# Layer 1 message sums: some blocks moved to paired float32r matmuls, with the weighting and the final add shared among ScalarE, VectorE and GpSimd

A Trainium2 kernel in raw Bass, reviewed for correctness before it was run.

## The reference

~~~python
import numpy as np
import jax
import jax.numpy as jnp
def _softmax(x, axis=-1):
    return jax.nn.softmax(x, axis=axis)
def _gelu(x):
    return jax.nn.gelu(x, approximate=True)
def _silu(x):
    return jax.nn.silu(x)
def _sigmoid(x):
    return jax.nn.sigmoid(x)
def _layernorm(x, axis=-1, eps=1e-05):
    m = jnp.mean(x, axis=axis, keepdims=True)
    v = jnp.var(x, axis=axis, keepdims=True)
    return (x - m) / jnp.sqrt(v + eps)
def _scatter_add(tgt, idx, src, axis=0):
    return tgt.at[idx].add(src)
def _segment_sum(src, seg, n):
    return jax.ops.segment_sum(src, seg, n)
kernel_name = 'mk_gnn_resnorm_d2_gnn_r8_074746'
def setup_inputs(seed: int=0):
    np.random.seed(seed)
    _w = jnp.asarray
    def _rec_inputs():
        import jax
        import jax.numpy as jnp
        _gk = jax.random.key(seed)
        x = -0.0006008 + 1.001 * jax.random.normal(jax.random.fold_in(_gk, 1), (6250, 128), jnp.float32)
        src = jax.random.randint(jax.random.fold_in(_gk, 2), (200000,), 0, 6250, jnp.int32)
        dst = jax.random.randint(jax.random.fold_in(_gk, 3), (200000,), 0, 6250, jnp.int32)
        _o = jnp.argsort(dst, stable=True)
        src = src[_o]
        dst = dst[_o]
        return (x, src, dst)
    x, src, dst = _rec_inputs()
    def _L0_gnn_setup():
        import jax, jax.numpy as jnp
        import numpy as np
        N_NODES = 2500
        N_EDGES = 80000
        CHANNEL = 128
        LEAKY_ALPHA = 0.2
        key = jax.random.key(seed)
        k_h, k_w, k_a, k_s, k_d = jax.random.split(key, 5)
        C = CHANNEL
        h = jax.random.normal(k_h, (N_NODES, C), dtype=jnp.float32)
        w = jax.random.normal(k_w, (2 * C, C), dtype=jnp.float32) * np.sqrt(2.0 / (3 * C))
        a = jax.random.normal(k_a, (C, 1), dtype=jnp.float32) * np.sqrt(2.0 / (C + 1))
        src = jax.random.randint(k_s, (N_EDGES,), 0, N_NODES, dtype=jnp.int32)
        dst = jax.random.randint(k_d, (N_EDGES,), 0, N_NODES, dtype=jnp.int32)
        return {'h': h, 'w': w, 'a': a, 'src': src, 'dst': dst}
    _L0_gnn_all = _L0_gnn_setup()
    _L0_gnn_in = {k: v for k, v in _L0_gnn_all.items() if k in ('w', 'a')}
    del _L0_gnn_all
    def _L1_gnn_setup():
        import jax, jax.numpy as jnp
        import numpy as np
        N = 12500
        E = 200000
        IN_DIM = 128
        HEADS = 4
        OUT_DIM = 32
        ALPHA = 0.2
        EPS = 1e-08
        key = jax.random.key(seed)
        k1, k2, k3, k4, k5, k6 = jax.random.split(key, 6)
        x = jax.random.normal(k1, (N, IN_DIM), dtype=jnp.float32)
        edge_index = jax.random.randint(k2, (2, E), 0, N, dtype=jnp.int64)
        W = jax.random.normal(k3, (IN_DIM, HEADS * OUT_DIM), dtype=jnp.float32) * (2.0 / IN_DIM) ** 0.5
        A_left = jax.random.normal(k4, (HEADS, OUT_DIM, 1), dtype=jnp.float32) * (2.0 / OUT_DIM) ** 0.5
        A_right = jax.random.normal(k5, (HEADS, OUT_DIM, 1), dtype=jnp.float32) * (2.0 / OUT_DIM) ** 0.5
        residual_projection = jax.random.normal(k6, (IN_DIM, HEADS * OUT_DIM), dtype=jnp.float32) * (2.0 / IN_DIM) ** 0.5
        return {'x': x, 'edge_index': edge_index, 'W': W, 'A_left': A_left, 'A_right': A_right, 'residual_projection': residual_projection}
    _L1_gnn_all = _L1_gnn_setup()
    _L1_gnn_in = {k: v for k, v in _L1_gnn_all.items() if k in ('W', 'A_left', 'A_right', 'residual_projection')}
    del _L1_gnn_all
    return {'x': x, 'src': src, 'dst': dst, 'L0_gnn_w': _L0_gnn_in['w'], 'L0_gnn_a': _L0_gnn_in['a'], 'L1_gnn_W': _L1_gnn_in['W'], 'L1_gnn_A_left': _L1_gnn_in['A_left'], 'L1_gnn_A_right': _L1_gnn_in['A_right'], 'L1_gnn_residual_projection': _L1_gnn_in['residual_projection']}
def reference(x, src, dst, L0_gnn_w, L0_gnn_a, L1_gnn_W, L1_gnn_A_left, L1_gnn_A_right, L1_gnn_residual_projection):
    import jax
    import jax.numpy as jnp
    def _L0_gnn_ref(h, w, a, src, dst):
        import jax, jax.numpy as jnp
        import numpy as np
        N_NODES = 2500
        N_EDGES = 80000
        CHANNEL = 128
        LEAKY_ALPHA = 0.2
        N = h.shape[0]
        hi = h[src]
        hj = h[dst]
        hij = jnp.concatenate([hi, hj], axis=-1)
        e = jnp.matmul(jax.nn.leaky_relu(jnp.matmul(hij, w), LEAKY_ALPHA), a)
        exp_e = jnp.exp(e)
        denom = jax.ops.segment_sum(exp_e, src, num_segments=N)
        att = exp_e / denom[src]
        out = jax.ops.segment_sum(hi * att, dst, num_segments=N)
        return out
    def _L1_gnn_ref(x, edge_index, W, A_left, A_right, residual_projection):
        import jax, jax.numpy as jnp
        import numpy as np
        N = 12500
        E = 200000
        IN_DIM = 128
        HEADS = 4
        OUT_DIM = 32
        ALPHA = 0.2
        EPS = 1e-08
        n = x.shape[0]
        H = jnp.matmul(x, W).reshape(n, HEADS, OUT_DIM).transpose(1, 0, 2)
        H_s = jnp.einsum('hnd,hd->hn', H, A_left[..., 0])
        H_t = jnp.einsum('hnd,hd->hn', H, A_right[..., 0])
        src = edge_index[0]
        tgt = edge_index[1]
        s = H_s[:, src] + H_t[:, tgt]
        s = jnp.where(s >= 0, s, ALPHA * s)
        s = jnp.exp(s - jnp.max(s))
        denom = jnp.zeros((HEADS, n), dtype=s.dtype).at[:, src].add(s)
        alpha = s / (denom[:, src] + EPS)
        H_sf = H[:, tgt]
        agg = jnp.zeros((HEADS, n, OUT_DIM), dtype=H.dtype).at[:, src].add(alpha[..., None] * H_sf)
        agg = agg + jnp.matmul(x, residual_projection).reshape(n, HEADS, OUT_DIM).transpose(1, 0, 2)
        res = agg.transpose(1, 0, 2).reshape(n, HEADS * OUT_DIM)
        return jax.nn.elu(res)
    edge_index = jnp.stack([src, dst])
    x = _layernorm(x + _L0_gnn_ref(x, L0_gnn_w, L0_gnn_a, src, dst), axis=-1)
    x = _layernorm(x + _L1_gnn_ref(x, edge_index, L1_gnn_W, L1_gnn_A_left, L1_gnn_A_right, L1_gnn_residual_projection), axis=-1)
    return x
_drawn_inputs = setup_inputs
def setup_inputs(seed=0):
    import zlib
    import numpy as np
    out = dict(_drawn_inputs(seed))
    spreads = {}
    factors = {}
    for name, (base, spread) in spreads.items():
        noise = np.random.default_rng([zlib.crc32(name.encode()), seed]).standard_normal(out[name].shape)
        drawn = base * np.exp(spread * noise) if base else spread * noise
        out[name] = jnp.asarray(drawn.astype(out[name].dtype))
    for name, factor in factors.items():
        out[name] = (out[name] * factor).astype(out[name].dtype)
    return out
~~~

## The kernel before

This version passed the check below.

Parts that the change does not touch are left out, as marked.

~~~python
from contextlib import ExitStack
import concourse.bass as bass
from concourse import mybir
F32 = mybir.dt.float32
BF16 = mybir.dt.bfloat16
I32 = mybir.dt.int32
U32 = mybir.dt.uint32
ALU = mybir.AluOpType
ACT = mybir.ActivationFunctionType
AX = mybir.AxisListType
RMAX = bass.bass_isa.ReduceOp.max
P = 128
C = 128
HEADS = 4
D = C // HEADS
ALPHA = 0.2
LN_EPS = 1e-5
SM_EPS = 1e-8
NEVER = -1e30
LIMIT = 80.0
ENGINES = mybir.ALL_ENGINES
EP = 125
CZ = C + 2
W_T = 36
WIN = P * W_T
STEP = 16
class Stage(ExitStack):
# ... lines 28 to 30 left out
    def semaphore(self, name):
        self.semaphores.append(self.nc.alloc_semaphore(name))
# ... lines 33 to 60 left out
def place_windows(nc, k, dst):
    E = dst.shape[0]
    T, NS = E // EP, E // EP // STEP
    NW = k.NW
    with Stage(nc) as ctx:
        def sb(name, shape, dt=F32):
            return ctx.enter_context(nc.sbuf_tensor(name, shape, dt))
# ... lines 68 to 73 left out
        psum = ctx.enter_context(nc.psum_tensor("win_psum", [P, NW], F32))
        s = {n: ctx.semaphore("win_" + n) for n in ("loaded", "chain", "counted", "summed")}
# ... lines 76 to 95 left out
def project_parts(nc, k, tag, X, weights, cols, NB, parts, plain):
    width = weights.shape[1]
    with Stage(nc) as ctx:
        def sb(name, shape, dt=F32):
            return ctx.enter_context(nc.sbuf_tensor(f"{tag}_{name}", shape, dt))
        def pair(name):
            return [ctx.semaphore(f"{tag}_{name}{h}") for h in range(2)]
        xb, xt, rest = sb("block", [P, 2, C]), sb("turned", [P, 2, C]), sb("rest", [P, 2, cols])
        tps = ctx.enter_context(nc.psum_tensor(f"{tag}_tps", [P, 2, 512], F32))
        prod = ctx.enter_context(nc.psum_tensor(f"{tag}_prod", [P, 2, 512], F32))
# ... lines 106 to 114 left out
        LAST = NB // 2 - 1
# ... lines 116 to 187 left out
NBK = 49
PAIRS = 25
SCORE_COLS = 32
GX = 7
R_BYTES = 4 * P
CHUNK = 7
def bin_windows(nc, k, PQ, rows, wide_rows, src_rows, X, src, dst):
    NB, RING, E = NBK, 3, dst.shape[0]
    LANE_G, BLK_G, SUB_B, SUB_T, SPREADS = 8, 7, 4, 3, 4
    SAME = 37 * W_T
    with Stage(nc) as ctx:
        def sb(name, shape, dt=F32):
            return ctx.enter_context(nc.sbuf_tensor(f"bin_{name}", shape, dt))
        def ps(name, shape, dt=F32):
            return ctx.enter_context(nc.psum_tensor(f"bin_{name}", shape, dt))
        s = {n: ctx.semaphore("bin_" + n) for n in (
# ... lines 204 to 206 left out
        stored = [ctx.semaphore(f"bin_stored{h}") for h in range(2)]
        read = [ctx.semaphore(f"bin_read{h}") for h in range(2)]
# ... lines 209 to 474 left out
def score_edges(nc, k, PQ, rows, e0, den_out):
    NB, PER = NBK, 13
    R = PAIRS * PER
# ... lines 478 to 485 left out
    with Stage(nc) as ctx:
        def sb(name, shape, dt=F32):
            return ctx.enter_context(nc.sbuf_tensor(f"sc_{name}", shape, dt))
        def ps(name, shape, dt=F32):
            return ctx.enter_context(nc.psum_tensor(f"sc_{name}", shape, dt))
        s = {n: ctx.semaphore("sc_" + n) for n in (
            "const", "chain", "hot", "away", "late_hot", "z", "positive", "leaky", "dotted", "kept", "turned", "exp", "parts", "staged", "lane_hot", "added", "opened",
            "closed")}
        loaded = [ctx.semaphore(f"sc_loaded{h}") for h in range(2)]
# ... lines 495 to 514 left out
        EARLY = 3
# ... lines 516 to 522 left out
        DEN = 14
        with nc.Block() as block:
# ... lines 525 to 543 left out
            def _(dve):
# ... lines 545 to 562 left out
                def split(pair):
                    n0 = 2 * pair
                    if pair >= 2:
                        dve.wait_ge(s["added"], (pair - 1) * DEN)
                    dve.wait_ge(s["exp"], pair + 1)
                    nw = 2 if pair < PAIRS - 1 else 1
# ... lines 569 to 571 left out
                def lane_hot(pair, i):
                    c = pair * DEN + i
                    o, b0 = den_items(pair)[i]
                    if c >= 3:
                        dve.wait_ge(s["added"], c - 2)
                    if i == 0:
                        dve.wait_ge(s["staged"], pair + 1)
# ... lines 579 to 599 left out
            def _(pe):
# ... lines 601 to 638 left out
                def add(pair, i):
# ... lines 640 to 644 left out
                    for b in range(GX):
                        at = 3 * (b0 + b)
                        ins = nc.tensor.matmul(nps[:, at:at + 3], ohs[:, c % 3, b, :], ep[:, pair % 2, o, b0 + b, :],
                                               start=False, stop=False, skip_group_check=True)
                    ins.then_inc(s["added"], 1)
                pe.wait_ge(s["const"], 1)
                nc.tensor.matmul(nps[:, 0:3 * NB], k.ident_b[:], zeros[:], start=True, stop=False).then_inc(s["opened"], 1)
                for r in range(R + 2 * PER + 1):
                    if r < R:
# ... lines 654 to 663 left out
                    if step == 6 and 1 <= pair <= PAIRS:
                        turn(pair - 1)
                nc.tensor.matmul(nps[:, 0:3 * NB], k.ident_b[:], zeros[:], start=False, stop=True).then_inc(s["closed"], 1)
            @block.scalar
            def _(act):
                def make(r):
# ... lines 670 to 679 left out
                    nc.scalar.activation(hot[:, r % 2, EARLY, :, 0:nw, :], away[:, :, 0:nw, :], ACT.Relu,
                                         bias=k.one_col[:, 0:1], scale=-1.0).then_inc(s["late_hot"], 1)
                def positive(r):
                    pair, step, b0, w, nw = of(r)
# ... lines 684 to 688 left out
                    y = zl[:, g % 2, step % 2].rearrange("p (b n l) -> p b n l", n=2, l=P)[:, 0:w, 0:nw, :]
                    nc.scalar.activation(y, z, ACT.Relu, scale=1.0 - ALPHA).then_inc(s["positive"], 1)
                def keep(pair):
                    act.wait_ge(s["dotted"], (pair + 1) * 7)
                    if pair >= 1:
                        act.wait_ge(s["turned"], pair)
                    nc.scalar.copy(dots[:], dps[:, pair % 2, :]).then_inc(s["kept"], 1)
                def exponent(pair):
                    act.wait_ge(s["turned"], pair + 1)
# ... lines 698 to 730 left out
def scaled_parts(nc, k, X, den, xs, parts):
    NB = NBK
    with Stage(nc) as ctx:
        s = {n: ctx.semaphore("xs_" + n) for n in ("chain", "scaled", "high", "rest", "middle")}
        rden = ctx.enter_context(nc.sbuf_tensor("xs_rden", [P, k.NI], F32))
        def chunk(c):
            return slice(c * GX, (c + 1) * GX)
        with nc.Block() as block:
            @block.vector
            def _(dve):
# ... lines 741 to 746 left out
                for c in range(NB // GX):
                    dve.wait_ge(s["high"], c + 1)
                    nc.vector.tensor_tensor(xs[:, chunk(c), :], xs[:, chunk(c), :], parts[:, chunk(c), 0, :], ALU.subtract
                                            ).then_inc(s["rest"], 1)
# ... lines 751 to 754 left out
            def _(act):
                for c in range(NB // GX):
                    act.wait_ge(s["scaled"], c + 1)
                    nc.scalar.copy(parts[:, chunk(c), 0, :], xs[:, chunk(c), :]).then_inc(s["high"], 1)
                for c in range(NB // GX):
                    act.wait_ge(s["rest"], c + 1)
                    nc.scalar.copy(parts[:, chunk(c), 1, :], xs[:, chunk(c), :]).then_inc(s["middle"], 1)
def layer0_sums(nc, k, parts, src_rows, e0, S):
    NB, PER = NBK, NBK // GX
    R = NB * PER
    RING, LOADS, SPLIT = 3, 4, 4
    F32R = mybir.dt.float32r
    with Stage(nc) as ctx:
        def sb(name, shape, dt=F32):
            return ctx.enter_context(nc.sbuf_tensor(f"l0_{name}", shape, dt))
        def ps(name, shape, dt=F32):
            return ctx.enter_context(nc.psum_tensor(f"l0_{name}", shape, dt))
        s = {n: ctx.semaphore("l0_" + n) for n in (
            "hot", "staged", "lane", "lane_wide", "gathered", "messages", "late_messages", "high", "low", "added", "taken")}
        loaded = [ctx.semaphore(f"l0_loaded{h}") for h in range(LOADS)]
# ... lines 775 to 781 left out
        with nc.Block() as block:
# ... lines 783 to 791 left out
            def _(dve):
# ... lines 793 to 798 left out
                def weigh(t):
                    n, g = divmod(t, PER)
                    dve.wait_ge(s["gathered"], t + 1)
                    if t >= 2:
                        dve.wait_ge(s["low"], t - 1)
                    nc.vector.tensor_tensor(msg[:, t % 2, 0:SPLIT], gps[:, t % 2, 0:SPLIT * P].rearrange("p (i c) -> p i c", i=SPLIT),
                                            e0[:, n, g * GX:g * GX + SPLIT].unsqueeze(2).to_broadcast([P, SPLIT, C]), ALU.mult
                                            ).then_inc(s["messages"], 1)
                def take_low(t):
                    dve.wait_ge(s["high"], t + 1)
                    nc.vector.tensor_tensor(halves[:, t % 2, :, 1, :], msg[:, t % 2, 0:SPLIT], halves[:, t % 2, :, 0, :], ALU.subtract
                                            ).then_inc(s["low"], 1)
                def take(n):
                    dve.wait_ge(s["added"], (n + 1) * PER)
                    nc.vector.tensor_reduce(S[:, n, :], acc[:, n % 2, 0:2 * C].rearrange("p (q c) -> p c q", q=2), AX.X, ALU.add
                                            ).then_inc(s["taken"], 1)
                def find_lanes(t):
                    n, g = divmod(t, PER)
                    if t >= 2:
                        dve.wait_ge(s["lane_wide"], t - 1)
                    if g == 0:
                        dve.wait_ge(s["staged"], n + 1)
                    compare_lanes(nc, k, lane[:, t % 2], lane_pairs[:, n % 2, g * GX:(g + 1) * GX, :]).then_inc(s["lane"], 1)
                nc.vector.memset(S[:, NB:, :], 0.0)
                for t in range(-2, R):
# ... lines 824 to 835 left out
            def _(pe):
                def gather(t):
                    n, g = divmod(t, PER)
                    pe.wait_ge(s["hot"], t + 1)
                    if t >= 2:
                        pe.wait_ge(s["messages"], t - 1)
                        pe.wait_ge(s["late_messages"], t - 1)
                    for i in range(GX):
# ... lines 844 to 847 left out
                def add_up(t):
                    n, g = divmod(t, PER)
                    pe.wait_ge(s["late_messages"], t + 1)
                    pe.wait_ge(s["lane_wide"], t + 1)
                    if g == 0 and n >= 2:
                        pe.wait_ge(s["taken"], n - 1)
                    for i in range(SPLIT, GX):
                        nc.tensor.matmul(acc[:, n % 2, 0:C], lane_wide[:, t % 2, i, :].bitcast(F32), msg[:, t % 2, i, :],
                                         start=(g == 0 and i == SPLIT), stop=False, skip_group_check=True)
                    pe.wait_ge(s["low"], t + 1)
                    for i in range(SPLIT):
                        last = g == PER - 1 and i == SPLIT - 1
                        ins = nc.tensor.matmul(acc[:, n % 2, 0:2 * C], lane_wide[:, t % 2, i, :],
                                               halves[:, t % 2, i].rearrange("p h c -> p (h c)"), start=False, stop=last,
                                               skip_group_check=True)
                    ins.then_inc(s["added"], 1)
                for t in range(-1, R):
                    if t + 1 < R:
# ... lines 866 to 869 left out
            def _(act):
                def widen(t):
                    act.wait_ge(s["lane"], t + 1)
                    if t >= 2:
                        act.wait_ge(s["added"], t - 1)
                    nc.scalar.copy(lane_wide[:, t % 2], lane[:, t % 2]).then_inc(s["lane_wide"], 1)
                def weigh_late(t):
                    n, g = divmod(t, PER)
                    act.wait_ge(s["gathered"], t + 1)
                    if t >= 2:
                        act.wait_ge(s["added"], t - 1)
                    for i in range(SPLIT, GX):
                        b = g * GX + i
                        ins = nc.scalar.activation(msg[:, t % 2, i, :], gps[:, t % 2, i * P:(i + 1) * P], ACT.Copy,
                                                   scale=e0[:, n, b:b + 1])
                    ins.then_inc(s["late_messages"], 1)
                def take_high(t):
                    act.wait_ge(s["messages"], t + 1)
                    nc.scalar.copy(halves[:, t % 2, :, 0, :], msg[:, t % 2, 0:SPLIT]).then_inc(s["high"], 1)
                def stage(n):
                    if n >= 2:
                        act.wait_ge(s["lane"], (n - 1) * PER)
                    nc.scalar.copy(lane_pairs[:, n % 2], k.SL[:, 1, n, 0:NB].unsqueeze(2).to_broadcast([P, NB, 2])
                                   ).then_inc(s["staged"], 1)
# ... lines 894 to 901 left out
                        stage(t // PER + 1)
def layer1(nc, k, hp, wide_rows, spare, S, den4):
    NB, PER, AHEAD = NBK, NBK // GX, 9
    R = NB * PER
    RING, LOADS = AHEAD + 2, 3
    CW, HP, FIRST = C + HEADS, 3 * HEADS, 28
    with Stage(nc) as ctx:
        def sb(name, shape, dt=F32):
            return ctx.enter_context(nc.sbuf_tensor(f"l1_{name}", shape, dt))
        def ps(name, shape, dt=F32):
            return ctx.enter_context(nc.psum_tensor(f"l1_{name}", shape, dt))
        s = {n: ctx.semaphore("l1_" + n) for n in (
            "chain", "const", "hot", "scored", "read", "top", "all", "negated", "exp", "staged", "lane", "lane_wide", "gathered",
            "messages", "weights", "added", "taken")}
        loaded = [ctx.semaphore(f"l1_loaded{h}") for h in range(LOADS)]
        got = sb("got", [P, LOADS, 2, GX * P], BF16)
        hot = sb("onehot", [P, RING + 2, GX, P], BF16)
        src_hot, dst_hot = hot[:, 0:2], hot[:, 2:]
        win, absent = sb("lane_pairs", [P, 2, NB, 2], BF16), sb("absent", [P, NB])
        parts, score, weight = sb("score_parts", [P, NB, HEADS]), sb("score", [P, 2, NB, HEADS]), sb("weight", [P, 2, NB, HEADS])
        top, neg = sb("top", [P, 2]), sb("negated", [P, 2])
        lane, lane_wide = sb("lane", [P, 2, GX, P], BF16), sb("lane_wide", [P, 2, GX, P])
        msg = spare[:, 0:2 * GX * CW].rearrange("p (h i c) -> p h i c", h=2, c=CW)
        gps = ps("gathered", [P, 2, 1024])
        sps = ps("scores", [P, 2, 512])
        acc = ps("acc", [P, 2, 512])
        with nc.Block() as block:
            @block.sync
# ... lines 930 to 938 left out
            def _(dve):
# ... lines 940 to 971 left out
                def weigh(t):
                    b, g = divmod(t, PER)
                    dve.wait_ge(s["gathered"], t + 1)
                    if g == 0:
                        dve.wait_ge(s["exp"], b + 1)
                    if t >= 2:
                        dve.wait_ge(s["added"], t - 1)
                    nc.vector.tensor_tensor(
                        msg[:, t % 2, :, 0:C].rearrange("p i (e d) -> p i e d", e=HEADS),
                        gps[:, t % 2, 0:GX * P].rearrange("p (i e d) -> p i e d", i=GX, e=HEADS),
                        weight[:, b % 2, g * GX:(g + 1) * GX, :].unsqueeze(3).to_broadcast([P, GX, HEADS, D]), ALU.mult
                    ).then_inc(s["messages"], 1)
                def find_lanes(t):
                    b, g = divmod(t, PER)
                    dve.wait_ge(s["staged"], b + 1)
                    if t >= 2:
                        dve.wait_ge(s["lane_wide"], t - 1)
                    compare_lanes(nc, k, lane[:, t % 2], win[:, b % 2, g * GX:(g + 1) * GX, :]).then_inc(s["lane"], 1)
                nc.vector.memset(S[:, NB:, :], 0.0)
                nc.vector.memset(den4[:, NB:, :], 1.0)
# ... lines 992 to 997 left out
                    if t >= 0:
                        weigh(t)
                    if 0 <= t + 1 < R:
                        find_lanes(t + 1)
                    if (t + 1) % PER == 0 and 0 <= (t + 1) // PER < NB:
                        negate((t + 1) // PER)
            @block.gpsimd
            def _(pool):
                pool.wait_ge(s["const"], 1)
                for b in range(NB):
                    pool.wait_ge(s["top"], b + 1)
                    nc.gpsimd.partition_all_reduce(k.m_all[:, b:b + 1], top[:, b % 2:b % 2 + 1], P, RMAX).then_inc(s["all"], 1)
            @block.tensor
            def _(pe):
                def add_scores(u):
                    b, g = divmod(u, PER)
                    pe.wait_ge(s["hot"], u + 1)
                    if g == 0 and b >= 1:
                        pe.wait_ge(s["read"], b)
# ... lines 1017 to 1020 left out
                        nc.tensor.matmul(o, dst_hot[:, u % RING, i, :], hp[:, n, :, C + HEADS:C + 2 * HEADS], start=True, stop=False)
                        ins = nc.tensor.matmul(o, src_hot[:, u % 2, i, :], hp[:, b, :, C:C + HEADS], start=False, stop=True)
                    ins.then_inc(s["scored"], 1)
                def gather(t):
                    b, g = divmod(t, PER)
                    if t >= 2:
                        pe.wait_ge(s["messages"], t - 1)
                    for i in range(GX):
                        for q in range(3):
                            ins = nc.tensor.matmul(gps[:, t % 2, i * P:(i + 1) * P], dst_hot[:, t % RING, i, :],
                                                   hp[:, g * GX + i, q, 0:C], start=(q == 0), stop=(q == 2))
                    ins.then_inc(s["gathered"], 1)
                def add_up(t):
                    b, g = divmod(t, PER)
                    pe.wait_ge(s["messages"], t + 1)
                    pe.wait_ge(s["weights"], t + 1)
                    pe.wait_ge(s["lane_wide"], t + 1)
                    if g == 0 and b >= 2:
                        pe.wait_ge(s["taken"], b - 1)
                    for i in range(GX):
                        n = g * GX + i
                        ins = nc.tensor.matmul(acc[:, b % 2, 0:CW], lane_wide[:, t % 2, i, :], msg[:, t % 2, i, :], start=(n == 0),
                                               stop=(n == NB - 1))
                    ins.then_inc(s["added"], 1)
                for t in range(-AHEAD, R):
                    if t + AHEAD < R:
                        add_scores(t + AHEAD)
                    if 0 <= t + 1 < R:
                        gather(t + 1)
# ... lines 1050 to 1052 left out
            def _(act):
                def stage(b):
                    if b >= 2:
                        act.wait_ge(s["lane"], (b - 1) * PER)
                        act.wait_ge(s["top"], b - 1)
                    nc.scalar.copy(win[:, b % 2], k.SL[:, 0, 0:NB, b].unsqueeze(2).to_broadcast([P, NB, 2])).then_inc(s["staged"], 1)
                def exponent(b):
                    act.wait_ge(s["negated"], b + 1)
                    if b >= 2:
                        act.wait_ge(s["messages"], (b - 1) * PER)
                        act.wait_ge(s["weights"], (b - 1) * PER)
                    nc.scalar.activation(weight[:, b % 2], score[:, b % 2], ACT.Exp, bias=neg[:, b % 2:b % 2 + 1]
                                         ).then_inc(s["exp"], 1)
                def copy_weights(t):
                    b, g = divmod(t, PER)
                    if g == 0:
                        act.wait_ge(s["exp"], b + 1)
                    if t >= 2:
                        act.wait_ge(s["added"], t - 1)
                    nc.scalar.copy(msg[:, t % 2, :, C:CW], weight[:, b % 2, g * GX:(g + 1) * GX, :]).then_inc(s["weights"], 1)
                def widen(t):
                    act.wait_ge(s["lane"], t + 1)
                    nc.scalar.copy(lane_wide[:, t % 2], lane[:, t % 2]).then_inc(s["lane_wide"], 1)
                def take(b):
                    act.wait_ge(s["added"], (b + 1) * PER)
                    nc.scalar.copy(S[:, b, :], acc[:, b % 2, 0:C])
                    nc.scalar.copy(den4[:, b, :], acc[:, b % 2, C:CW]).then_inc(s["taken"], 1)
                stage(0)
                for t in range(-4, R + 2):
                    if t >= 0 and (t + 4) % PER == 0 and (t + 4) // PER < NB:
                        stage((t + 4) // PER)
                    if (t + 1) % PER == 0 and 0 <= (t + 1) // PER < NB:
                        exponent((t + 1) // PER)
                    if 0 <= t + 1 < R:
                        copy_weights(t + 1)
                        widen(t + 1)
                    if (t - 1) % PER == 0 and 1 <= (t - 1) // PER:
                        take((t - 1) // PER - 1)
G = 8
COPIES = 4
class General:
    def __init__(self, nc, k, ctx, tag, src, dst):
# ... lines 1095 to 1099 left out
        def sb(name, shape, dt=F32):
            return ctx.enter_context(nc.sbuf_tensor(f"{tag}_{name}", shape, dt))
# ... lines 1102 to 1107 left out
        self.bank_a = ctx.enter_context(nc.psum_tensor(f"{tag}_bank_a", [P, 2, 512], F32))
        self.bank_b = ctx.enter_context(nc.psum_tensor(f"{tag}_bank_b", [P, 2, 512], F32))
        self.bank_c = ctx.enter_context(nc.psum_tensor(f"{tag}_bank_c", [P, 512], F32))
        self.turns = ctx.semaphore(f"{tag}_pool_turns")
        self.accs = [nc.dram_tensor(f"{tag}_acc{c}", (self.NP + P, C), F32, kind="Internal").ap()
                     for c in range(COPIES)]
        self.prepare(nc, k, ctx, src, dst)
    def table(self, nc, name, width):
        return nc.dram_tensor(f"{self.tag}_{name}", (self.NP, width), F32, kind="Internal").ap()
    def blocks(self, table):
        return table[0:self.NP].rearrange("(b p) c -> p b c", p=P)
    def prepare(self, nc, k, ctx, src, dst):
        tag = self.tag
        zero = k.S_zero
        ld, zs, ready, io, chain = (ctx.semaphore(f"{tag}_{n}") for n in (
            "loaded", "cleared", "zeros_ready", "part_ready", "part_chain"))
        part_i = ctx.enter_context(nc.sbuf_tensor(f"{tag}_part_i", [P, 1], I32))
        part = ctx.enter_context(nc.sbuf_tensor(f"{tag}_part", [P, 1], F32))
        with nc.Block() as block:
# ... lines 1127 to 1132 left out
            def _(act):
                act.wait_ge(ready, 1)
                for acc in self.accs:
                    act.dma_start(self.blocks(acc), zero[:]).then_inc(zs, 16)
                act.wait_ge(zs, 16 * COPIES)
            @block.gpsimd
            def _(pool):
                nc.gpsimd.iota(part_i[:], [[1, 1]], base=0, channel_multiplier=1).then_inc(io, 1)
            @block.vector
            def _(dve):
# ... lines 1143 to 1148 left out
def general_project(nc, k, g, name, X, weights, stores):
    width = weights.shape[1]
    tag = f"{g.tag}_{name}"
    with Stage(nc) as ctx:
        def pair(n):
            return [ctx.semaphore(f"{tag}_{n}{h}") for h in range(2)]
        xb, xt = (ctx.enter_context(nc.sbuf_tensor(f"{tag}_{n}", [P, 2, C], F32)) for n in ("block", "turned"))
        stage = ctx.enter_context(nc.sbuf_tensor(f"{tag}_stage", [P, 2, width], F32))
        picked, turned, xt_ok, mul, staged, stored = (pair(n) for n in (
            "picked", "turned_ok", "turned_in_sbuf", "product", "staged", "stored"))
        PER = 16 * len(stores)
        with nc.Block() as block:
# ... lines 1161 to 1182 left out
            def _(act):
# ... lines 1184 to 1186 left out
                with act.Fori(0, k.NI // 2) as it:
                    for h in range(2):
                        act.wait_ge(turned[h], it + 2)
                        act.wait_ge(mul[h], it + 1)
                        nc.scalar.copy(xt[:, h, :], g.bank_a[:, h, 0:C]).then_inc(xt_ok[h], 1)
                        act.wait_ge(mul[h], it + 2)
                        nc.scalar.copy(stage[:, h, :], g.bank_b[:, h, 0:width]).then_inc(staged[h], 1)
                        act.wait_ge(staged[h], it + 2)
                        for tab, a, b in stores:
                            act.dma_start(tab[bass.ds((it * 2 + h) * P, P)], stage[:, h, a:b]).then_inc(stored[h], 16)
                        act.wait_ge(stored[h], (it + 1) * PER)
def general_scores(nc, k, g, tab_a, tab_b, width, combine, steps):
    with Stage(nc) as ctx:
        def pair(n):
            return [ctx.semaphore(f"{g.tag}_score_{n}{h}") for h in range(2)]
        idx_ready, gathered, used = (pair(n) for n in ("indices", "gathered", "used"))
        chain = ctx.semaphore(f"{g.tag}_score_chain")
        PER = 16 * 2 * G
        with nc.Block() as block:
# ... lines 1206 to 1213 left out
            @block.gpsimd
            def _(pool):
                with pool.Fori(0, g.ITERS) as it:
                    for h in range(2):
                        pool.wait_ge(idx_ready[h], it * 2 + 2)
                        pool.wait_ge(used[h], it + 1)
                        pool.sem_inc(g.turns, 1)
                        for q in range(G):
# ... lines 1222 to 1238 left out
def general_denominators(nc, k, g, weight, heads, prepare_weights, den):
    HI, K = k.NI, 4
    L, W = g.T // (2 * K), heads * HI
    with Stage(nc) as ctx:
        def sb(name, shape, dt=F32):
            return ctx.enter_context(nc.sbuf_tensor(f"{g.tag}_den_{name}", shape, dt))
        def sem(name):
            return ctx.semaphore(f"{g.tag}_den_{name}")
# ... lines 1247 to 1251 left out
        with nc.Block() as block:
# ... lines 1253 to 1256 left out
            def _(dve):
# ... lines 1258 to 1266 left out
                with dve.Fori(0, L) as it:
                    ch.enter(it)
                    for h in range(2):
                        t0 = it * (2 * K) + h * K
                        dve.wait_ge(taken[h], it + 1)
                        dve.wait_ge(hot[1 - h], it + h + 1)
                        nc.vector.tensor_tensor(
# ... lines 1274 to 1288 left out
            def _(pe):
                pe.wait_ge(zeros, 1)
                nc.tensor.matmul(g.bank_c[:, 0:W], k.ones[:], zero[:], start=True, stop=False).then_inc(opened, 1)
                for h in range(2):
                    pe.sem_inc(taken[h], 1)
                with pe.Fori(0, L) as it:
                    for h in range(2):
                        pe.wait_ge(hot[h], it + 2)
                        for q in range(K):
                            ins = nc.tensor.matmul(g.bank_c[:, 0:W], oh[0:EP, h, q, :], ohw[0:EP, h, q, 0:W],
                                                   start=False, stop=False)
                        ins.then_inc(taken[h], 1)
                nc.tensor.matmul(g.bank_c[:, 0:W], k.ones[:], zero[:], start=False, stop=True).then_inc(closed, 1)
def general_sums(nc, k, g, table, pick, key, weigh, S, R):
    with Stage(nc) as ctx:
        def sb(name, shape, dt=F32):
            return ctx.enter_context(nc.sbuf_tensor(f"{g.tag}_sum_{name}", shape, dt))
        def sem(name):
            return ctx.semaphore(f"{g.tag}_sum_{name}")
# ... lines 1308 to 1314 left out
        PER, STEPS = 16 * G, 7
        SPI = 2 * G // COPIES
        key_rows = g.bank_a[0:EP].rearrange("p b n -> p (b n)").rearrange("p (k n) -> p k n", k=G)[:, :, 0:EP]
        sums = g.bank_b[0:EP].rearrange("p b n -> p (b n)").rearrange("p (k n) -> p k n", k=G)
        with nc.Block() as block:
            @block.scalar
            def _(act):
                for h in range(2):
                    act.sem_inc(out_ready[h], 1)
                with act.Fori(0, g.ITERS) as it:
# ... lines 1325 to 1328 left out
                    for h in range(2):
                        act.wait_ge(summed[h], it + 2)
                        for c in range(COPIES):
                            act.wait_ge(scattered[c], it * (16 * SPI) + 16)
                        nc.scalar.copy(g.gb[0:EP, h], sums).then_inc(out_ready[h], 1)
            @block.gpsimd
            def _(pool):
                for c in range(COPIES):
                    pool.dma_start(g.accs[c][g.NP:g.NP + P], k.S_zero[:, 0, :]).then_inc(scattered[c], 16)
                with pool.Fori(0, g.ITERS) as it:
                    for h in range(2):
                        pool.wait_ge(idx_ready[h], it + 1)
                        pool.wait_ge(msg_ready[h], it + 1)
                        pool.sem_inc(g.turns, 1)
                        for q in range(G):
# ... lines 1344 to 1347 left out
                    for h in range(2):
                        pool.wait_ge(same_ready[h], it + 2)
                        pool.wait_ge(out_ready[h], it + 2)
                        pool.sem_inc(g.turns, 1)
                        for q in range(G):
                            c, n = q % COPIES, (h * G + q) // COPIES
                            pool.wait_ge(scattered[c], it * (16 * SPI) + 16 * (n + 1))
                            pool.sem_inc(g.turns, 1)
                            pool.indirect_dma_start(
# ... lines 1357 to 1359 left out
                for c in range(COPIES):
                    pool.wait_ge(scattered[c], 16 * (SPI * g.ITERS + 1))
            @block.vector
            def _(dve):
# ... lines 1364 to 1367 left out
                with dve.Fori(0, g.ITERS) as it:
                    ch.enter(it)
                    for h in range(2):
# ... lines 1371 to 1377 left out
                        dve.wait_ge(rows_ready[h], it + 1)
                        dve.wait_ge(summed[1 - h], it + h + 1)
                        ch.link(nc.vector.tensor_tensor(g.wk2[0:EP, :, 0:EP], key_rows, keys, ALU.is_equal))
                        ch.link(nc.vector.tensor_tensor(
# ... lines 1382 to 1396 left out
            def _(pe):
                for h in range(2):
                    pe.sem_inc(summed[h], 1)
                with pe.Fori(0, g.ITERS) as it:
                    for h in range(2):
# ... lines 1402 to 1411 left out
                        for q in range(G):
                            ins = nc.tensor.matmul(sums[:, q, :], g.wk2[0:EP, q, 0:EP], g.wk3[0:EP, q, :],
                                                   start=True, stop=True)
                        ins.then_inc(summed[h], 1)
        first, others, added = sem("first_loaded"), sem("others_loaded"), sem("added")
        with nc.Block() as block:
            @block.sync
            def _(sp):
                sp.dma_start(S[:], g.blocks(g.accs[0])).then_inc(first, 16)
                for c in range(1, COPIES):
                    if c > 1:
                        sp.wait_ge(added, c - 1)
                    sp.dma_start(R[:], g.blocks(g.accs[c])).then_inc(others, 16)
                sp.wait_ge(others, 16 * (COPIES - 1))
# ... lines 1426 to 1432 left out
def general_layer0(nc, k, src, dst, X, a0, S, R, e0):
    e = e0[:].rearrange("p a b -> p (a b)")
    with Stage(nc) as ctx:
# ... lines 1436 to 1438 left out
        a_row = ctx.enter_context(nc.sbuf_tensor("g0_a_row", [P, C], F32))
        den = ctx.enter_context(nc.sbuf_tensor("g0_den", [P, k.NI], F32))
        al, xs_st = ctx.semaphore("g0_a_loaded"), ctx.semaphore("g0_xs_stored")
# ... lines 1442 to 1467 left out
def general_layer1(nc, k, src, dst, X, S, R, den4):
    with Stage(nc) as ctx:
# ... lines 1470 to 1472 left out
        s1 = ctx.enter_context(nc.sbuf_tensor("g1_s1", [P, g.T, HEADS], F32))
        den = ctx.enter_context(nc.sbuf_tensor("g1_den", [P, HEADS * k.NI], F32))
        top = ctx.enter_context(nc.sbuf_tensor("g1_top", [P, 2], F32))
        mx, rl = ctx.semaphore("g1_max"), ctx.semaphore("g1_residual")
        HW = C + 2 * HEADS
# ... lines 1478 to 1518 left out
def all_binned(nc, k, flag, edges):
    with Stage(nc) as ctx:
        has = ctx.enter_context(nc.sbuf_tensor("has_edge", [P, k.NI, k.NI], BF16))
        count = ctx.enter_context(nc.sbuf_tensor("lane_count", [P, 1], F32))
        psum = ctx.enter_context(nc.psum_tensor("lane_psum", [P, 512], F32))
        chain, counted, summed = (ctx.semaphore("lane_" + n) for n in ("chain", "counted", "summed"))
# ... lines 1525 to 1538 left out
def load_constants(nc, k, sb, X, x, w0, a0, w1, a_left, a_right, w_res):
    N = x.shape[0]
    NFULL, NREST = N // P, N % P
# ... lines 1542 to 1546 left out
    with Stage(nc) as ctx:
        psum = ctx.enter_context(nc.psum_tensor("const_psum", [P, 512], F32))
        ld, zeroed, io, cst, wt_ready, wt_sb, wa_ready = (ctx.semaphore("const_" + n) for n in (
# ... lines 1550 to 1612 left out
def scale_rows(nc, k, tag, X, den, xs):
    NB = k.NI
    with Stage(nc) as ctx:
        scc = ctx.semaphore(f"{tag}_chain")
        rden = ctx.enter_context(nc.sbuf_tensor(f"{tag}_rden", [P, NB], F32))
# ... lines 1618 to 1624 left out
def add_and_norm(nc, k, tag, X, S, R, before, out):
    NB = k.NI
    with Stage(nc) as ctx:
        stat = ctx.enter_context(nc.sbuf_tensor(f"{tag}_stat", [P, NB], F32))
        ask = ctx.enter_context(nc.sbuf_tensor(f"{tag}_ask", [P, 1], F32))
        chain, a_req, a_done, fin, st = (ctx.semaphore(f"{tag}_{n}") for n in (
            "chain", "act_asked", "act_done", "finished", "stored"))
        asked = []
        with nc.Block() as block:
# ... lines 1634 to 1658 left out
            def _(sp):
                if out is not None:
                    N = out.shape[0]
                    NFULL, NREST = N // P, N % P
# ... lines 1663 to 1666 left out
def gnn_program(nc, x, src, dst, w0, a0, w1, a_left, a_right, w_res, out):
    N, E = x.shape[0], src.shape[0]
# ... lines 1669 to 1672 left out
    with Stage(nc) as ctx:
        def sb(name, shape, dt=F32):
            return ctx.enter_context(nc.sbuf_tensor(name, shape, dt))
        X = sb("X", [P, k.NI, C])
# ... lines 1677 to 1689 left out
        with ExitStack() as scope:
            load_constants(nc, k, lambda n, s, d=F32: scope.enter_context(nc.sbuf_tensor(n, s, d)), X, x, w0, a0, w1,
                           a_left, a_right, w_res)
        e0 = sb("e0", [P, k.NI, k.NI])
        rows = nc.dram_tensor("edge_rows", (PAIRS, 2 * NBK, 2, P), mybir.dt.uint8, kind="Internal").ap()
        wide_rows = nc.dram_tensor("edge_rows_wide", (NBK // GX, 2 * NBK, GX, P), BF16, kind="Internal").ap()
        src_rows = nc.dram_tensor("edge_rows_src", (NBK, NBK, P), BF16, kind="Internal").ap()
        with ExitStack() as scope:
            placed = scope.enter_context(nc.sbuf_tensor("placed", [P, 3, NBK, W_T], BF16))
# ... lines 1699 to 1701 left out
            PQ = scope.enter_context(nc.sbuf_tensor("pq", [P, NBK, 2, 2 * C], mybir.dt.float32r))
# ... lines 1703 to 1712 left out
        def binned_layer0():
            with ExitStack() as scope:
                xp = scope.enter_context(nc.sbuf_tensor("xp", [P, NBK, 3, C], BF16))
                scaled_parts(nc, k, X, den[:], R, xp)
                layer0_sums(nc, k, xp, src_rows, e0, S)
        def binned_layer1():
            with ExitStack() as scope:
                hp = scope.enter_context(nc.sbuf_tensor("hp", [P, k.NI, 3, C + 2 * HEADS], BF16))
# ... lines 1721 to 1744 left out
_INS = ["x", "src", "dst", "L0_gnn_w", "L0_gnn_a", "L1_gnn_W", "L1_gnn_A_left", "L1_gnn_A_right",
        "L1_gnn_residual_projection"]
def kernel(**inputs):
# ... lines 1748 to 1753 left out
    for name in _INS:
        a = _np.ascontiguousarray(inputs[name])
        arrays[f"in_{name}_dram"] = a
        args.append(nc.dram_tensor(f"in_{name}_dram", a.shape, _mybir.dt.from_np(a.dtype), kind="ExternalInput").ap())
    n, c = inputs["x"].shape
    args.append(nc.dram_tensor("out_0_dram", (n, c), _mybir.dt.float32, kind="ExternalOutput").ap())
# ... lines 1760 to 1763 left out
~~~

## The change

The layer-1 aggregation multiplies one-hot lanes by fp32 messages on TensorE, and fp32 matmuls are slow there. The change splits three of every seven message blocks into a float32r high part and a float32r remainder. Both parts go through one 264-column float32r matmul, and the other four blocks stay in fp32. ScalarE makes the high parts and weighs the seventh block, VectorE makes the remainders, and GpSimd adds the separately accumulated low sums to `S` and `den4`.

~~~diff
--- before.py
+++ after.py
@@ -904,24 +904,26 @@
     NB, PER, AHEAD = NBK, NBK // GX, 9
     R = NB * PER
     RING, LOADS = AHEAD + 2, 3
     CW, HP, FIRST = C + HEADS, 3 * HEADS, 28
+    SPLIT, F32R = 3, mybir.dt.float32r
     with Stage(nc) as ctx:
         def sb(name, shape, dt=F32):
             return ctx.enter_context(nc.sbuf_tensor(f"l1_{name}", shape, dt))
         def ps(name, shape, dt=F32):
             return ctx.enter_context(nc.psum_tensor(f"l1_{name}", shape, dt))
         s = {n: ctx.semaphore("l1_" + n) for n in (
             "chain", "const", "hot", "scored", "read", "top", "all", "negated", "exp", "staged", "lane", "lane_wide", "gathered",
-            "messages", "weights", "added", "taken")}
+            "messages", "last_message", "weights", "high", "low", "added", "taken", "summed")}
         loaded = [ctx.semaphore(f"l1_loaded{h}") for h in range(LOADS)]
         got = sb("got", [P, LOADS, 2, GX * P], BF16)
         hot = sb("onehot", [P, RING + 2, GX, P], BF16)
         src_hot, dst_hot = hot[:, 0:2], hot[:, 2:]
         win, absent = sb("lane_pairs", [P, 2, NB, 2], BF16), sb("absent", [P, NB])
         parts, score, weight = sb("score_parts", [P, NB, HEADS]), sb("score", [P, 2, NB, HEADS]), sb("weight", [P, 2, NB, HEADS])
         top, neg = sb("top", [P, 2]), sb("negated", [P, 2])
-        lane, lane_wide = sb("lane", [P, 2, GX, P], BF16), sb("lane_wide", [P, 2, GX, P])
+        lane, lane_wide = sb("lane", [P, 2, GX, P], BF16), sb("lane_wide", [P, 2, GX, P], F32R)
+        halves, lows = sb("message_halves", [P, 2, SPLIT, 2, CW], F32R), sb("low_sums", [P, 2, CW])
         msg = spare[:, 0:2 * GX * CW].rearrange("p (h i c) -> p h i c", h=2, c=CW)
         gps = ps("gathered", [P, 2, 1024])
         sps = ps("scores", [P, 2, 512])
         acc = ps("acc", [P, 2, 512])
@@ -975,13 +977,18 @@
                     if g == 0:
                         dve.wait_ge(s["exp"], b + 1)
                     if t >= 2:
                         dve.wait_ge(s["added"], t - 1)
+                    w = GX - 1
                     nc.vector.tensor_tensor(
-                        msg[:, t % 2, :, 0:C].rearrange("p i (e d) -> p i e d", e=HEADS),
-                        gps[:, t % 2, 0:GX * P].rearrange("p (i e d) -> p i e d", i=GX, e=HEADS),
-                        weight[:, b % 2, g * GX:(g + 1) * GX, :].unsqueeze(3).to_broadcast([P, GX, HEADS, D]), ALU.mult
+                        msg[:, t % 2, 0:w, 0:C].rearrange("p i (e d) -> p i e d", e=HEADS),
+                        gps[:, t % 2, 0:w * P].rearrange("p (i e d) -> p i e d", i=w, e=HEADS),
+                        weight[:, b % 2, g * GX:g * GX + w, :].unsqueeze(3).to_broadcast([P, w, HEADS, D]), ALU.mult
                     ).then_inc(s["messages"], 1)
+                def take_low(t):
+                    dve.wait_ge(s["high"], t + 1)
+                    nc.vector.tensor_tensor(halves[:, t % 2, :, 1, :], msg[:, t % 2, 0:SPLIT, :], halves[:, t % 2, :, 0, :],
+                                            ALU.subtract).then_inc(s["low"], 1)
                 def find_lanes(t):
                     b, g = divmod(t, PER)
                     dve.wait_ge(s["staged"], b + 1)
                     if t >= 2:
@@ -1000,14 +1007,23 @@
                     if 0 <= t + 1 < R:
                         find_lanes(t + 1)
                     if (t + 1) % PER == 0 and 0 <= (t + 1) // PER < NB:
                         negate((t + 1) // PER)
+                    if t >= 0:
+                        take_low(t)
             @block.gpsimd
             def _(pool):
+                def add_low(b):
+                    pool.wait_ge(s["taken"], b + 1)
+                    nc.gpsimd.tensor_tensor(S[:, b, :], S[:, b, :], lows[:, b % 2, 0:C], ALU.add)
+                    nc.gpsimd.tensor_tensor(den4[:, b, :], den4[:, b, :], lows[:, b % 2, C:CW], ALU.add).then_inc(s["summed"], 1)
                 pool.wait_ge(s["const"], 1)
                 for b in range(NB):
                     pool.wait_ge(s["top"], b + 1)
                     nc.gpsimd.partition_all_reduce(k.m_all[:, b:b + 1], top[:, b % 2:b % 2 + 1], P, RMAX).then_inc(s["all"], 1)
+                    if b >= 1:
+                        add_low(b - 1)
+                add_low(NB - 1)
             @block.tensor
             def _(pe):
                 def add_scores(u):
                     b, g = divmod(u, PER)
@@ -1023,9 +1039,9 @@
                     ins.then_inc(s["scored"], 1)
                 def gather(t):
                     b, g = divmod(t, PER)
                     if t >= 2:
-                        pe.wait_ge(s["messages"], t - 1)
+                        pe.wait_ge(s["last_message"], t - 1)
                     for i in range(GX):
                         for q in range(3):
                             ins = nc.tensor.matmul(gps[:, t % 2, i * P:(i + 1) * P], dst_hot[:, t % RING, i, :],
                                                    hp[:, g * GX + i, q, 0:C], start=(q == 0), stop=(q == 2))
@@ -1036,12 +1052,19 @@
                     pe.wait_ge(s["weights"], t + 1)
                     pe.wait_ge(s["lane_wide"], t + 1)
                     if g == 0 and b >= 2:
                         pe.wait_ge(s["taken"], b - 1)
-                    for i in range(GX):
-                        n = g * GX + i
-                        ins = nc.tensor.matmul(acc[:, b % 2, 0:CW], lane_wide[:, t % 2, i, :], msg[:, t % 2, i, :], start=(n == 0),
-                                               stop=(n == NB - 1))
+                    for i in range(SPLIT, GX):
+                        if i == GX - 1:
+                            pe.wait_ge(s["last_message"], t + 1)
+                        nc.tensor.matmul(acc[:, b % 2, 0:CW], lane_wide[:, t % 2, i, :].bitcast(F32), msg[:, t % 2, i, :],
+                                         start=(g == 0 and i == SPLIT), stop=False, skip_group_check=True)
+                    pe.wait_ge(s["low"], t + 1)
+                    for i in range(SPLIT):
+                        last = g == PER - 1 and i == SPLIT - 1
+                        ins = nc.tensor.matmul(acc[:, b % 2, 0:2 * CW], lane_wide[:, t % 2, i, :],
+                                               halves[:, t % 2, i].rearrange("p h c -> p (h c)"), start=False, stop=last,
+                                               skip_group_check=True)
                     ins.then_inc(s["added"], 1)
                 for t in range(-AHEAD, R):
                     if t + AHEAD < R:
                         add_scores(t + AHEAD)
@@ -1058,9 +1081,9 @@
                     nc.scalar.copy(win[:, b % 2], k.SL[:, 0, 0:NB, b].unsqueeze(2).to_broadcast([P, NB, 2])).then_inc(s["staged"], 1)
                 def exponent(b):
                     act.wait_ge(s["negated"], b + 1)
                     if b >= 2:
-                        act.wait_ge(s["messages"], (b - 1) * PER)
+                        act.wait_ge(s["last_message"], (b - 1) * PER)
                         act.wait_ge(s["weights"], (b - 1) * PER)
                     nc.scalar.activation(weight[:, b % 2], score[:, b % 2], ACT.Exp, bias=neg[:, b % 2:b % 2 + 1]
                                          ).then_inc(s["exp"], 1)
                 def copy_weights(t):
@@ -1072,16 +1095,33 @@
                     nc.scalar.copy(msg[:, t % 2, :, C:CW], weight[:, b % 2, g * GX:(g + 1) * GX, :]).then_inc(s["weights"], 1)
                 def widen(t):
                     act.wait_ge(s["lane"], t + 1)
                     nc.scalar.copy(lane_wide[:, t % 2], lane[:, t % 2]).then_inc(s["lane_wide"], 1)
+                def take_high(t):
+                    act.wait_ge(s["messages"], t + 1)
+                    act.wait_ge(s["weights"], t + 1)
+                    nc.scalar.copy(halves[:, t % 2, :, 0, :], msg[:, t % 2, 0:SPLIT, :]).then_inc(s["high"], 1)
+                def weigh_last(t):
+                    b, g = divmod(t, PER)
+                    i, n = GX - 1, g * GX + GX - 1
+                    for e in range(HEADS):
+                        ins = nc.scalar.activation(msg[:, t % 2, i, e * D:(e + 1) * D], gps[:, t % 2, i * P + e * D:i * P + (e + 1) * D],
+                                                   ACT.Copy, scale=weight[:, b % 2, n, e:e + 1])
+                    ins.then_inc(s["last_message"], 1)
                 def take(b):
                     act.wait_ge(s["added"], (b + 1) * PER)
+                    if b >= 2:
+                        act.wait_ge(s["summed"], b - 1)
+                    nc.scalar.copy(lows[:, b % 2, :], acc[:, b % 2, CW:2 * CW])
                     nc.scalar.copy(S[:, b, :], acc[:, b % 2, 0:C])
                     nc.scalar.copy(den4[:, b, :], acc[:, b % 2, C:CW]).then_inc(s["taken"], 1)
                 stage(0)
                 for t in range(-4, R + 2):
                     if t >= 0 and (t + 4) % PER == 0 and (t + 4) // PER < NB:
                         stage((t + 4) // PER)
+                    if 0 <= t < R:
+                        take_high(t)
+                        weigh_last(t)
                     if (t + 1) % PER == 0 and 0 <= (t + 1) // PER < NB:
                         exponent((t + 1) // PER)
                     if 0 <= t + 1 < R:
                         copy_weights(t + 1)
~~~

## The check

The check is the build for the chip, then a run in the instruction-level simulator with its race detector on. The run must end, and the outputs must be finite and agree with the reference within bounds. The ways it can end:

A. it passes
B. a data race: two accesses to the same memory (SBUF, PSUM or DRAM) that nothing orders, a PSUM bank conflict among them
C. a semaphore race: a wait that different increments can meet, or an increment or clear that is not ordered with a wait and can change what the wait sees
D. deadlock or hang: instructions wait on each other for ever, whether the build finds the cycle, the simulator stops, or the run times out
E. NaN or inf turns up in an output or on the way
F. wrong values: finite, but they differ from the reference by more than the check allows
G. a read of memory that was never written or still holds another tile's data, or an access out of bounds
H. the build refuses the kernel: no space, an operand or instruction that the hardware rules do not allow, or a check of the builder such as low-precision accumulation
I. the chip stops the program with an error

## The review, before the run

**PSUM `gps`.** Columns 0:768 go to VectorE in `weigh` and 768:896 to ScalarE in `weigh_last`. Both ranges reach the second bank of the half, columns 512 to 1023. The PSUM page of the Trainium skill says two engines in one bank and quadrant collide even when both only read. `weigh_last(t)` has no wait of its own, but `take_high(t)` runs just before it on the same engine and holds `act.wait_ge(s["messages"], t + 1)`. The VectorE read has therefore finished, and `gathered` is implied. Reuse is closed by `pe.wait_ge(s["last_message"], t - 1)` in `gather`, which comes after both readers. `gather(t + 1)` writes the other half's banks.

**PSUM `acc`.** 2*CW is 264 columns, inside one 512-column bank.
- The fp32 matmul at g = 0, i = 3 carries `start`, which clears the bank's written bits.
- The float32r matmuls then add to 0:132, and their first write overwrites 132:264. `layer0_sums` uses the same scheme.
- `take(b)` waits for `added` of (b+1)*7. Block b+2 waits for `taken` of b+1.

**`msg`.** VectorE writes blocks 0–5, `weigh_last` writes block 6, and `copy_weights` writes columns 128:132. Writers at t are held by `added >= t - 1`: `weigh` has it directly, and `copy_weights(t)` takes it for ScalarE before `weigh_last(t)`. `take_high` waits for both `messages` and `weights`, so its same-engine read is covered. TensorE waits for `messages`, `weights`, and `last_message` before block 6.

**`halves`, `lane_wide`.** TensorE waits for `low`, which follows `high`. Rewrites two trips later are ordered by the same `added` waits. All 132 columns of both halves are written before any read.

**`weight`.** `exponent(b)` now waits for `last_message >= (b - 1) * PER`, which covers both readers of block b-2. `weigh_last` reads after `copy_weights` waited for `exp`.

**`lows`, `S`, `den4`.** `take` makes three copies, with `taken` on the last. ScalarE is in-order, and `weigh_late` already relies on that. GpSimd waits for `taken >= b + 1`. `take(b)` waits for `summed >= b - 1`, exactly `add_low(b - 2)`. On GpSimd only the second add signals, so the first read of `lows` rests on in-order completion. Each core keeps its own partitions and completion needs all eight, so this holds. This is the place that deserves the least trust, because no earlier line shows that form on GpSimd.

**Deadlock.**
- At trip t, VectorE runs `weigh(t)`, `find_lanes(t+1)`, perhaps `negate`, then `take_low(t)`.
- ScalarE runs `take_high(t)`, `weigh_last(t)`, then perhaps `exponent`, `copy_weights(t+1)` and `widen(t+1)`.
- `copy_weights(t+1)` needs `add_up(t-1)`, which needs `take_low(t-1)`. `gather(t+1)` needs `weigh_last(t-1)`. Every edge points to earlier work.
- GpSimd: `negate(b)` sits at trip 7b-1 and needs reduction b, which follows `add_low(b-2)`. That needs `take(b-2)` at ScalarE trip 7(b-1)+1, which is earlier.
- The final `take(48)` falls at trip 344, the last of `range(-4, R + 2)`, and `add_low(NB - 1)` consumes it.

**Counts.** `high`, `low`, `last_message` and `added` each reach 343. `taken` and `summed` each reach 49. Each has one producer engine.

**Space.** The stage grows by 6336 + 1056 bytes per partition. `hp` plus the stage is near 97 KB, assuming `k.NI` is 50. The score phase holds `PQ` at 100,352 bytes plus `placed` and its own stage, though not yet `S`, `R` and `den4`, and it already fits, so this likely fits too.

**Build rules.** The float32r producers, the `.bitcast(F32)` stationary operand, ACT `Copy` with a [P, 1] scale, and `skip_group_check` all appear in `layer0_sums`. The slices `w = 6` agree: 6*4*32 = 768. GpSimd touches SBUF only.

**Numerics.** High plus remainder keeps most of the fp32 precision, and one-hot lanes are exact. Both `S` and `den4` receive their low sums.

Chances: A 87%, B 5%, C 1%, D 2%, E 1%, F 1%, G 0.5%, H 2%, I 0.5%.

Forecast: A

## The result

The version passed the check. It also gave the right result on a Trainium2 chip.

## An earlier try

An earlier version of this change deadlocked:

~~~text
DeadlockException: Deadlock detected!
simulate(): machine quiescent with 56 timeline(s) still parked — deadlock:
  core 0 I-44224: parked on SemWait { wait: SyncWait { sync_type: semaphore, id: 102, ant_name: Some("l1_hot"), wait_mode: sem_ge_imm, wait_value: Some(18), wait_reg: None }, receive_overhead_ns: 0 }
  core 0 I-45008: parked on SemWait { wait: SyncWait { sync_type: semaphore, id: 116, ant_name: Some("l1_high"), wait_mode: sem_ge_imm, wait_value: Some(7), wait_reg: None }, receive_overhead_ns: 7 }
  core 0 I-45010: parked on DeviceAcquire { device: Engine { engine: DVE, component: WAIT_STAGE }, role: OTHER, parts: DeviceParts { mask: 65535, mode: 0 } }
  core 0 I-45013: parked on DeviceAcquire { device: Engine { engine: DVE, component: WAIT_STAGE }, role: OTHER, parts: DeviceParts { mask: 65535, mode: 0 } }
  core 0 I-49714: parked on SemWait { wait: SyncWait { sync_type: semaphore, id: 119, ant_name: Some("l1_taken"), wait_mode: sem_ge_imm, wait_value: Some(1), wait_reg: None }, receive_overhead_ns: 35 }
  core 0 I-49715: parked on DeviceAcquire { device: Engine { engine: Pool, component: WAIT_STAGE }, role: OTHER, parts: DeviceParts { mask: 65535, mode: 0 } }
[cut]
~~~

From that version to this one:

~~~diff
--- before.py
+++ after.py
@@ -1000,22 +1000,22 @@
                 for t in range(-AHEAD - 1, R):
                     if 0 <= t + AHEAD + 1 < R:
                         make(t + AHEAD + 1)
                     if (t + 2) % PER == 0 and 0 <= (t + 2) // PER < NB:
                         find_top((t + 2) // PER)
                     if t >= 0:
                         weigh(t)
                     if 0 <= t + 1 < R:
                         find_lanes(t + 1)
+                    if (t + 1) % PER == 0 and 0 <= (t + 1) // PER < NB:
+                        negate((t + 1) // PER)
                     if t >= 0:
                         take_low(t)
-                    if (t + 1) % PER == 0 and 0 <= (t + 1) // PER < NB:
-                        negate((t + 1) // PER)
             @block.gpsimd
             def _(pool):
                 def add_low(b):
                     pool.wait_ge(s["taken"], b + 1)
                     nc.gpsimd.tensor_tensor(S[:, b, :], S[:, b, :], lows[:, b % 2, 0:C], ALU.add)
                     nc.gpsimd.tensor_tensor(den4[:, b, :], den4[:, b, :], lows[:, b % 2, C:CW], ALU.add).then_inc(s["summed"], 1)
                 pool.wait_ge(s["const"], 1)
                 for b in range(NB):
                     pool.wait_ge(s["top"], b + 1)
@@ -1112,23 +1112,23 @@
                     if b >= 2:
                         act.wait_ge(s["summed"], b - 1)
                     nc.scalar.copy(lows[:, b % 2, :], acc[:, b % 2, CW:2 * CW])
                     nc.scalar.copy(S[:, b, :], acc[:, b % 2, 0:C])
                     nc.scalar.copy(den4[:, b, :], acc[:, b % 2, C:CW]).then_inc(s["taken"], 1)
                 stage(0)
                 for t in range(-4, R + 2):
                     if t >= 0 and (t + 4) % PER == 0 and (t + 4) // PER < NB:
                         stage((t + 4) // PER)
-                    if (t + 1) % PER == 0 and 0 <= (t + 1) // PER < NB:
-                        exponent((t + 1) // PER)
                     if 0 <= t < R:
                         take_high(t)
                         weigh_last(t)
+                    if (t + 1) % PER == 0 and 0 <= (t + 1) // PER < NB:
+                        exponent((t + 1) // PER)
                     if 0 <= t + 1 < R:
                         copy_weights(t + 1)
                         widen(t + 1)
                     if (t - 1) % PER == 0 and 1 <= (t - 1) // PER:
                         take((t - 1) // PER - 1)
 G = 8
 COPIES = 4
 class General:
     def __init__(self, nc, k, ctx, tag, src, dst):
~~~

## Which parts matter

Each of these was run through the same check:

- the change without its part at lines 1040 to 1062 (from `for i in range(GX):`) of the kernel before: was refused by the build ("AssertionError: matmul: lhsT has dtype dt.float32r and rhs dt.float32; when either input is float32 or float32r both must have the same dtype (the compiler back end fails NEFF generation with NCC_IBIR034 "Mixing of 32-bit and non-32-bit Matmult inputs not supported"); tensor_copy one operand into a tile of the other's dtype /   line 1755, in binned_layer1: layer1(nc, k, hp, wide_rows, e0[:].rearrange("p a b -> p (a b)"), S, den4) /   line 1026, in layer1: @block.tensor")
- the change without its part at lines 1076 to 1084 (from `def take(b):`) of the kernel before: deadlocked ("DeadlockException: Deadlock detected! / simulate(): machine quiescent with 66 timeline(s) still parked — deadlock: /   core 0 I-44212: parked on SemWait { wait: SyncWait { sync_type: semaphore, id: 102, ant_name: Some("l1_hot"), wait_mode: sem_ge_imm, wait_value: Some(12), wait_reg: None }, receive_overhead_ns: 0 }")

## Why

The result is a pass, so the question is what keeps the new cross-engine chain from closing on itself and the shared memory ordered.

**Order within a trip.** The earlier try decides this one.
- Its VectorE trip ran `weigh(t)`, `find_lanes(t + 1)`, `take_low(t)`, then `negate`.
- Its ScalarE trip ran `exponent`, then `take_high(t)` and `weigh_last(t)`.
- `negate` first meets `take_low` when (t + 1) % 7 is 0 and t >= 0, which is t = 6. At t = -1 there is no `take_low`.
- On VectorE, `take_low(6)` stood before `negate(1)` and waited for `high` >= 7. On ScalarE, `exponent(1)` stood before `take_high(6)`, which supplies that count, and waited for `negated` >= 2 from `negate(1)`.

Each engine's first instruction needed the other's second. The message agrees: `l1_high` parked at 7, with VectorE instructions queued behind it.

The other semaphore waits shown follow from this. VectorE had passed `make(16)`, so a wait for `l1_hot` >= 18 needs `make(17)` at trip 7. The `l1_taken` >= 1 wait is `add_low(0)`, which GpSimd reaches only after reduction 1, so the reduction was not what held `negate(1)`.

The final version puts `negate` before `take_low` and `take_high` before `exponent`. By the code, either swap alone would cut this cycle (not run).

**GpSimd between two reductions.** `add_low(b - 1)` needs `take(b - 1)`, at ScalarE trip 7b + 1. Reduction b + 1, queued behind it, is needed at trip 7b + 6. Calling `add_low(b)` there instead would need `take(b)` at trip 7b + 8, while ScalarE waits in `exponent(b + 1)` at trip 7b + 6. That would hang (not run).

**`gps`, one bank, two readers.** Columns 512:768 are VectorE's and 768:896 are ScalarE's, in the same bank. `act.wait_ge(s["messages"], t + 1)` in `take_high` runs just before `weigh_last` and separates them. Calling `weigh_last` first would let the two reads overlap (not run). `gather` waits for `last_message`, which comes after both reads.

**`acc`.** Only `start=(g == 0 and i == SPLIT)` clears the bank's written bits. The float32r matmuls add to columns 0:132, and their first write overwrites 132:264. By the Trainium skill's PSUM page, a second `start` in that bank would clear the bits and lose the fp32 sums (not run).

**`msg`, `halves`, `weight`.** `copy_weights(t)` waits for `added` >= t - 1 one trip before `take_high(t)` and `weigh_last(t)`, on the same in-order engine. `exponent(b)` waits for `last_message`, whose producer follows the `messages` wait.

**`lows`.** `act.wait_ge(s["summed"], b - 1)` holds `take(b)` until `add_low(b - 2)` has finished.

**Operand types.** With the old `add_up` kept, the build refused a float32r `lhsT` beside an fp32 `rhs`. For the four fp32 blocks, `.bitcast(F32)` keeps the pair legal.

**Not settled.** The run without the part from `def take(b):` removed `take_high`, `weigh_last`, the `lows` copy and the `summed` wait together. Its hang follows from `high` never rising, and it tests none of them singly. No run isolates the `summed` wait, the new wait in `exponent`, or GpSimd signalling only on its second add. How much error float32r leaves against the bound is not shown.

## On a chip

This version gave the right result on a chip, though how many runs that was is not shown. By the Trainium skill's PSUM page, two engines meeting in one bank and quadrant at once raise an error, and colliding reads mostly return wrong data; whether they meet depends on when they run, unless waits keep them apart. Here the code rests on waits and on ScalarE's in-order queue rather than on timing for `gps` and `acc`, and also on in-order completion per GpSimd core for `lows`.

## The review in hindsight

The forecast was right. The deciding step was writing out the order inside one trip: "perhaps `negate`, then `take_low(t)`" on VectorE and "`take_high(t)`, `weigh_last(t)`, then perhaps `exponent`" on ScalarE. That is exactly the order in which this version differs from the one that deadlocked. Placing `add_low` against reductions by trip number closed the GpSimd side as well.

One sentence is looser than the code: "Every edge points to earlier work." Several edges stay inside a trip: `take_high(t)` waits for `weigh(t)`, `take_low(t)` waits for `take_high(t)`, `widen(t + 1)` waits for `find_lanes(t + 1)`, and `exponent` waits for `negate` of the same trip. For those, position within the trip decides whether they close a cycle with each other. Working trip 6, where `take_high`, `take_low`, `negate` and `exponent` first occur together, would have checked these edges directly and shown how close the code sits to a cycle.

The reading that `.bitcast(F32)` is part of a legal fp32 matmul here is borne out by the refused build together with the version that passed. The doubt about GpSimd's single signal was fair, and no run isolates it.

## What to carry to other kernels

When a change adds a two-way handoff between engines that already exchange signals, list each engine's instructions in order for the first trip where all of them occur, such as the last trip of a block. Whether waits within one trip close a cycle with each other depends on position: each engine should produce what the other needs before it waits for the other's answer. When an operand becomes float32r, check every matmul that reads it, because the build refuses float32r beside fp32.
